# A change to a kernel

A Trainium2 kernel in raw Bass. Each change is traced through the code before it is run; then its result is given, and at the end why.

## The inputs

From the reference program:

~~~python
kernel_name = 'mk_seq_postln_d2_jaxref_r8_37ae21'
~~~

The reference program's inputs, by name, type and shape:

~~~text
L0_attn_x: float32 [4, 1024, 128]
L0_attn_t: float32 [512, 128]
L0_ffn_w_shared_in: float32 [128, 256]
L0_ffn_w_shared_out: float32 [128, 128]
L0_ffn_w1_shared: float32 [128, 256]
L0_ffn_w2: float32 [8, 128, 128]
L0_ffn_w_gate: float32 [128, 8]
L0_ffn_gate_bias: float32 [8]
L1_attn_phazor: float32 [128, 2]
L1_attn_phazor_init: float32 [128, 2]
L1_attn_last_conv_re: float32 [128]
L1_attn_last_conv_im: float32 [128]
L1_ffn_w_shared_in: float32 [128, 256]
L1_ffn_w_shared_out: float32 [128, 128]
L1_ffn_w1_shared: float32 [128, 256]
L1_ffn_w2: float32 [8, 128, 128]
L1_ffn_w_gate: float32 [128, 8]
L1_ffn_gate_bias: float32 [8]
~~~

## The kernel

This version passes the check below. Parts that the changes do not touch are left out, as marked.

~~~python
import numpy as np
import concourse.bass as bass
from concourse import mybir
from contextlib import ExitStack
F32 = mybir.dt.float32
BF16 = mybir.dt.bfloat16
ALU = mybir.AluOpType
ACT = mybir.ActivationFunctionType
AX = mybir.AxisListType
ADD, SUB, MUL = ALU.add, ALU.subtract, ALU.mult
P = 128
BATCH, TIME = 4, 1024
TAPS = 512
CHUNKS = TIME // P
WIDE = BATCH * P
HALF = WIDE // 2
GROUP = 512
TILES = GROUP // P
EXPERTS = 8
# ... lines 20 to 24 left out
HEADS = EXPERTS // 2
UNITS = 2 + 4 * TILES
SCALAR_PAIRS = (0, 1, 2, 3)
# ... lines 28 to 30 left out
def vector_pair(pair):
    return 2 + 2 * HEADS * sum(1 if p in SCALAR_PAIRS else 2 for p in range(pair))
def vector_ops(pair, half, tile):
    return vector_pair(pair) + 2 * HEADS * (half + 1) - 2 + tile + 1
def scalar_ops(pair, tile):
    return 2 * HEADS * SCALAR_PAIRS.index(pair) + HEADS * (tile + 1)
VECTOR_OPS = vector_pair(TILES)
SCALAR_OPS = 2 * HEADS * len(SCALAR_PAIRS)
# ... lines 39 to 67 left out
def constants():
# ... lines 69 to 71 left out
    return {
# ... lines 73 to 76 left out
        "rank": np.tile(np.arange(EXPERTS, 0, -1, dtype=np.float32), (P, 2 * TILES, 1)),
    }
def build(nc, d, out):
    ctx = ExitStack()
    with ctx:
        def sb(name, shape, dt=F32):
            return ctx.enter_context(nc.sbuf_tensor(name, shape, dt))
        def sem(name):
            return ctx.enter_context(nc.semaphore(name))
        xy = sb("xy", [P, CHUNKS, WIDE])
        y_all = xy[:].rearrange("p n (b c) -> p n b c", b=BATCH)
# ... lines 88 to 106 left out
        rank = sb("rank", [P, 2 * TILES, EXPERTS])
# ... lines 108 to 113 left out
        tok1 = sb("tok1", [P, 2, TILES, P])
        x1T = sb("x1T", [P, 2, GROUP])
        tok2 = sb("tok2", [P, 2, TILES, P])
        tok4 = late[0].rearrange("p (g t c) -> p g t c", g=2, t=TILES)
        x2T = sb("x2T", [P, 2, GROUP])
        y = [sb(f"y{l}", [P, 2, TILES, P]) for l in range(2)]
        part = sb("part", [P, 2, HEADS, 2, P])
# ... lines 121 to 125 left out
        NT = 2 * TILES
# ... lines 127 to 130 left out
        NB = [[sb(f"bn{i}_{g}", [P, TILES, 6]) for g in range(2)] for i in range(2)]
        SM = [[sb(f"sm{i}_{g}", [P, TILES, 2]) for g in range(2)] for i in range(2)]
        VE, NM, RS, SH, DM, QM, VR = ([[sb(f"{n}{i}_{g}", [P, TILES]) for g in range(2)] for i in range(2)]
                                      for n in ("ve", "nm", "rs", "shift", "dm", "qm", "vr"))
        stats1, sums1 = sb("stats1", [P, BATCH * NT, 6]), sb("sums1", [P, BATCH * NT, 2])
        nm1, dm1, qm1, vr1, ve1, rs1, sh1 = (sb(n, [P, BATCH, NT])
# ... lines 137 to 140 left out
        phazor, phazor_init, last = sb("phazor", [P, 2]), sb("phazor_init", [P, 2]), sb("last", [P, 2])
# ... lines 142 to 156 left out
        x_loaded = [[sem(f"x_loaded{h}_{n}") for n in range(CHUNKS)] for h in range(2)]
        t_loaded, param_loaded = sem("t_loaded"), sem("param_loaded")
        fwd_loaded = [sem(f"fwd_loaded{i}") for i in range(3)]
        inv_loaded, const_loaded = sem("inv_loaded"), sem("const_loaded")
        weights_loaded = [sem(f"weights_loaded{l}") for l in range(2)]
        set_up = sem("set_up")
        dve_t, fwd_step = sem("dve_t"), [sem(f"fwd_step{h}") for h in range(2)]
        fwd_scaled = sem("fwd_scaled")
        t_block, x_block, t_kept = sem("t_block"), sem("x_block"), sem("t_kept")
        dve_t0 = sem("dve_t0")
        products, spectra, z_block, z_kept = sem("products"), sem("spectra"), sem("z_block"), sem("z_kept")
        dve_inv, pool_inv = sem("dve_inv"), sem("pool_inv")
        pool_col, pool_tab, dve_tab = sem("pool_col"), sem("pool_tab"), sem("dve_tab")
# ... lines 170 to 175 stand in the diff
        gate_done, up_done, silu_done, h_done = (sem(n) for n in ("gate_done", "up_done", "silu_done", "h_done"))
        o_ready, combined, weighed, part_added, y_done = (
            sem(n) for n in ("o_ready", "combined", "weighed", "part_added", "y_done"))
        driven, scanned, turned, added = sem("driven"), sem("scanned"), sem("turned"), sem("added")
        summed = sem("summed")
        tok4_free = [sem(f"tok4_free{g}") for g in range(2)]
        x_dram = d["L0_attn_x"].rearrange("b (n p) c -> p n b c", p=P)
        out_dram = out.rearrange("b (g n p) c -> p b g n c", p=P, g=2)
        T_DVE = ["delta", "re3", "V3", "A", "re1", "re5", "C", "V1", "V5", "Em", "Ep", "Fm", "Fp", "re2", "re4",
# ... lines 185 to 189 left out
        INV_POOL = ["aR", "p", "e", "ep", "y0", "y6"]
        U_READY = {1: "V1", 5: "V5", 3: "V3", 2: "re2", 4: "re4", 0: "k6"}
        def after(steps, name):
            return steps.index(name) + 1
        GATE_STEPS = 19
        LN_STEPS, LN1_STEPS = TILES + 5, NT + 5
# ... lines 196 to 199 left out
        def ch_use(i):
            if isinstance(i, int) and i == 0:
                return {1: (2, 3), 2: (4, 5), 3: (6, 7)}
            if isinstance(i, int) and i == BATCH - 1:
# ... lines 204 to 206 left out
        def norm_number(norm, b, g):
            return {2: (0, b * 4 + g), 3: (0, b * 4 + 2 + g), 4: (1, b * 2 + g + AHEAD)}[norm]
        def early(n):
            return isinstance(n, int) and n < 2
        def double_tables(engine, queue, done, steps, j):
            n, tmp = 1 << j, table_tmp
            r, i_ = powers[:, j, 0:1], powers[:, j, 1:2]
            def tick(ins):
                steps.append(0)
                ins.then_inc(done, 1)
            if steps:
                queue.wait_ge(done, len(steps))
# ... lines 219 to 222 left out
            queue.wait_ge(done, len(steps))
            tick(engine.tensor_tensor(cosT[:, n:2 * n], cosT[:, n:2 * n], tmp[:, 0:n], SUB))
            tick(engine.tensor_tensor(sinT[:, n:2 * n], sinT[:, n:2 * n], tmp[:, 512:512 + n], ADD))
        def forward_transform(engine, queue, half, part):
            tt, scaled = engine.tensor_tensor, []
            def stt(out, a, factor, b, op0, op1):
                if half == 0:
                    return engine.scalar_tensor_tensor(out, a, factor, b, op0, op1)
                k = {0: 0, 1: 1, 2: 4, 3: 6}[part] + len(scaled)
# ... lines 232 to 242 left out
            if part == 0:
# ... lines 244 to 254 left out
            if part == 1:
# ... lines 256 to 266 left out
            if part == 2:
# ... lines 268 to 275 left out
            if part == 3:
# ... lines 277 to 289 left out
        def _(sp):
            sp.dma_start(t_in, d["L0_attn_t"].rearrange("(n p) c -> p n c", p=P)).then_inc(t_loaded, 16)
            for half in range(2):
                b = 2 * half
                for n in (0, 6, 2, 4, 1, 5, 3, 7):
                    sp.dma_start(y_all[:, n, b:b + 2], x_dram[:, n, b:b + 2]).then_inc(x_loaded[half][n], 16)
                if half == 0:
                    sp.dma_start(fwd[:, 2:4], d["fwd"][:, 2:4]).then_inc(fwd_loaded[1], 16)
                    sp.dma_start(fwd[:, 0:5:4], d["fwd"][:, 0:5:4]).then_inc(fwd_loaded[2], 16)
                    sp.dma_start(inv[:], d["inv"]).then_inc(inv_loaded, 16)
                l, w = half, f"L{half}_ffn_"
                sp.dma_start(w_sin[l][:], d[w + "w_shared_in"]).then_inc(weights_loaded[l], 16)
                sp.dma_start(w_rin[l][:], d[w + "w1_shared"]).then_inc(weights_loaded[l], 16)
                sp.dma_start(w_sout[l][:], d[w + "w_shared_out"]).then_inc(weights_loaded[l], 16)
                sp.dma_start(w_exp[l][:], d[w + "w2"].rearrange("e h c -> h e c")).then_inc(weights_loaded[l], 16)
                sp.dma_start(w_gate[l][:], d[w + "w_gate"]).then_inc(weights_loaded[l], 16)
                sp.dma_start(bias[l][:], d[w + "gate_bias"].partition_broadcast(P)).then_inc(weights_loaded[l], 16)
            for g in range(2):
                sp.sem_inc(tok4_free[g], 16)
            sp.sem_inc(dve_ln[1], AHEAD * LN_STEPS)
            sp.sem_inc(pool_ln[1], AHEAD * 3)
            sp.sem_inc(normed[1], AHEAD)
# ... lines 312 to 317 stand in the diff
            store(BATCH - 1)
            for g in range(2):
                sp.wait_ge(tok4_free[g], 16 * (BATCH + 1))
        @block.tensor
        def _(pe):
            mm = nc.tensor.matmul
            def filter_block(i):
                k = ORDER[i]
                if i >= 2:
                    pe.wait_ge(t_kept, i - 1)
                for o in range(2):
                    for q in range(2):
                        last = mm(t_ps[i % 2][:, o * P:(o + 1) * P], fwd[:, k, 2 * o + q, :], t_u[:, k, q, :],
                                  start=(q == 0), stop=(q == 1))
                last.then_inc(t_block, 1)
            def forward_block(half, i):
                k = ORDER[i]
                pe.wait_ge(fwd_step[half], after(FWD, U_READY[k]))
                if half == 1 and i == 0:
                    pe.wait_ge(combined, VECTOR_OPS)
                    pe.wait_ge(weighed, SCALAR_OPS)
                if i >= 3:
                    pe.wait_ge(products, 24 * half + 4 * (i - 2))
                for o in range(2):
                    for q in range(2):
                        last = mm(x_ps[i % 3][o], fwd[:, k, 2 * o + q, :], u[k][q], start=(q == 0), stop=(q == 1))
                last.then_inc(x_block, 1)
            def inverse_block(half, i):
# ... lines 346 to 353 left out
                for o in range(2):
                    for q in range(2):
                        last = mm(x_ps[i % 3][o], inv[:, k, 2 * o + q, :], spec[k][q], start=(q == 0), stop=(q == 1))
                last.then_inc(z_block, 1)
            def channels(norm, b, g):
                if norm == 1:
                    use = g if isinstance(b, int) and b == 0 else ch_use(b - 1)[1][g]
                else:
                    use = ch_use(b)[norm][g]
                if norm == 1:
                    pe.wait_ge(normed1, b * 2 + g + 1)
                else:
                    stage, n = norm_number(norm, b, g)
                    pe.wait_ge(normed[stage], n + 1)
                if not (isinstance(use, int) and use == 0):
                    pe.wait_ge(ch_copied, use)
                for t in range(TILES):
                    last = nc.tensor.transpose(to_ch[:, t * P:(t + 1) * P], (tok1, tok2, tok3)[norm - 1][:, g, t, :],
                                               ident[:])
                last.then_inc(ch_ready, 1)
            def to_tokens(zT, g, ready, count, read, value):
                pe.wait_ge(ready, count)
                pe.wait_ge(read, value)
                for t in range(TILES):
                    last = nc.tensor.transpose(to_tok[:, t * P:(t + 1) * P], zT[:, g, t * P:(t + 1) * P], ident[:])
                last.then_inc(tok_ready, 1)
            def logits(s, l, xT, use, read=None, value=None):
# ... lines 381 to 383 left out
                for t in range(2 * TILES):
                    last = mm(route_ps[:, t * EXPERTS:(t + 1) * EXPERTS],
                              xT[:, t // TILES, (t % TILES) * P:(t % TILES + 1) * P], w_gate[l][:],
                              start=True, stop=True)
                last.then_inc(logits_done, 1)
            def unit_read(n, u):
                pair, half, tile = (u - 2) // 4, (u - 2) // 2 % 2, u % 2
                if u < 2:
                    pe.wait_ge(combined, n * VECTOR_OPS + u + 1)
                elif half == 1 and pair in SCALAR_PAIRS:
                    pe.wait_ge(weighed, n * SCALAR_OPS + scalar_ops(pair, tile))
                else:
                    pe.wait_ge(combined, n * VECTOR_OPS + vector_ops(pair, half, tile))
            def hidden(s, l, xT, unit, use, last=None, odd=False):
# ... lines 398 to 401 left out
                if unit == 2 or unit == 0 and not (isinstance(s, int) and s == 0):
                    pe.wait_ge(h_done, s * 4 + unit - 1)
                elif kind == 1 and isinstance(last, str) and last == "spectra":
# ... lines 405 to 407 left out
                elif kind == 1 and isinstance(last, str):
                    pe.wait_ge(h_done, s * 4 + unit - 3)
                elif kind == 1 and last is not None:
                    unit_read(last, UNITS - 5 + unit)
                    unit_read(last, UNITS - 4 + unit)
                elif kind == 1:
                    pe.wait_ge(z_kept, 12 if isinstance(s, int) and s == 0 else 24)
                mm(gate_ps[:], w[:, 0:P], xT[:, g, :], start=True, stop=True).then_inc(gate_done, 1)
                mm(up_ps[:], w[:, P:2 * P], xT[:, g, :], start=True, stop=True).then_inc(up_done, 1)
            def experts(s, l, odd, hooks, after=None):
# ... lines 418 to 427 left out
                for g in range(2):
                    o = bank(unit)
                    for t in range(TILES):
                        last = mm(o[:, t * P:(t + 1) * P], h_shared[l][:, g, t * P:(t + 1) * P], w_sout[l][:],
                                  start=True, stop=True)
                    last.then_inc(o_ready, 1)
                    unit += 1
                for pair in range(TILES):
                    if pair in hooks:
                        hooks[pair]()
                    for half in range(2):
                        w = w_exp[l][:, half * HEADS:(half + 1) * HEADS, :].rearrange("p e c -> p (e c)")
                        for tile in range(2):
                            g, t = pair // 2, 2 * (pair % 2) + tile
# ... lines 442 to 444 left out
            def tokens3(i, g, s):
                if g == 0:
                    to_tokens(zT, 0, added, i * 2 + 1, dve_gate, s * GATE_STEPS + 1)
                else:
                    to_tokens(zT, 1, added, i * 2 + 2, normed[0], norm_number(3, i, 0)[1] + 1)
            def experts0(i):
                experts(s_next(i), 0, True, {0: lambda: channels(3, i, 0), 2: lambda: channels(3, i, 1)})
                logits(s_next(i) + 1, 1, x3T, ch_use(i)[3][1] + 1, normed[0], norm_number(3, i, 1)[1] + 1)
            def start():
# ... lines 454 to 458 left out
                for unit in range(4):
                    hidden(1, 0, x1T, unit, ch_use(0)[1][1] + 1, last="spectra")
# ... lines 461 to 468 left out
            def body(i, more=True):
                ch = ch_use(i)
                for unit in range(4):
                    hidden(s_mid(i), 1, x3T, unit, i * 6 + 2, last=s_mid(i) - 1, odd=True)
                    if unit == 1:
                        channels(2, i, 0)
                if more:
                    channels(1, i + 1, 0)
                    for unit in range(4):
                        hidden(s_next(i), 0, x1T, unit, ch[1][unit // 2] + 1, last="hidden", odd=True)
# ... lines 479 to 510 left out
            with pe.Fori(1, BATCH - 1) as i:
                body(i)
            body(BATCH - 1, more=False)
            final, use = 2 * BATCH - 1, ch_use(BATCH - 1)[3][0]
            for unit in range(4):
                if unit == 2:
                    channels(3, BATCH - 1, 1)
                    logits(final, 1, x3T, use + 2, normed[0], norm_number(3, BATCH - 1, 1)[1] + 1)
                hidden(final, 1, x3T, unit, use + 1 + unit // 2, last=final - 1)
            experts(final, 1, True, {}, after=final)
        @block.scalar
        def _(act):
            act.dma_start(phazor[:], d["L1_attn_phazor"]).then_inc(param_loaded, 16)
            act.dma_start(phazor_init[:], d["L1_attn_phazor_init"]).then_inc(param_loaded, 16)
            act.dma_start(last[:, 0:1], d["L1_attn_last_conv_re"].rearrange("(p o) -> p o", o=1)).then_inc(param_loaded, 16)
            act.dma_start(last[:, 1:2], d["L1_attn_last_conv_im"].rearrange("(p o) -> p o", o=1)).then_inc(param_loaded, 16)
# ... lines 527 to 532 left out
                nc.scalar.activation(t_spec[:, k], t_ps[i % 2][:, 0:2 * P].rearrange("p (a c) -> p a c", a=2),
                                     ACT.Copy).then_inc(t_kept, 1)
            def keep_inverse(half, i):
                act.wait_ge(z_block, 6 * half + i + 1)
                for o in range(2):
                    nc.scalar.activation(z[ORDER[i]][o], x_ps[i % 3][o], ACT.Copy).then_inc(z_kept, 1)
            def normalise1(b, g):
                act.wait_ge(pool_ln1, (b + 1) * 3)
                for t in range(TILES):
                    chunk = g * TILES + t
# ... lines 543 to 554 stand in the diff
                last.then_inc(normed[stage], 1)
            def copy_channels(xT, g, use):
                act.wait_ge(ch_ready, use + 1)
                nc.scalar.activation(xT[:, g, :], to_ch[:], ACT.Copy).then_inc(ch_copied, 1)
            def silu(s, unit, odd=False, first=False):
                act.wait_ge(gate_done, s * 4 + unit + 1)
                if not (first and unit < 2):
                    act.wait_ge(h_done, s * 4 + unit - 1)
                nc.scalar.activation(sil[:, unit % 2, :], hidden_ps(unit, odd)[0][:], ACT.Silu).then_inc(silu_done, 1)
            def exponentials(s):
                act.wait_ge(dve_gate, s * GATE_STEPS + 3)
                nc.scalar.activation(expo[:], logit[:], ACT.Exp).then_inc(exp_done, 1)
            def weigh(s, l, odd, pair, first=False):
                turn = SCALAR_PAIRS.index(pair)
                act.wait_ge(dve_gate, (s + 1) * GATE_STEPS)
                if not (first and turn < 2):
                    act.wait_ge(y_done, s * len(SCALAR_PAIRS) + turn - 1)
                for tile in range(2):
                    act.wait_ge(o_ready, s * UNITS + 2 + 4 * pair + 2 + tile + 1)
                    for e in range(HEADS, EXPERTS):
                        nc.scalar.activation(part[:, (turn + odd * len(SCALAR_PAIRS)) % 2, e - HEADS, tile, :],
                                             expert_out(odd, 1, tile, e), ACT.Copy,
                                             scale=gate_w[l][:, 2 * pair + tile, e:e + 1]).then_inc(weighed, 1)
            def experts0(i, mid=True):
                s, ch = s_next(i), ch_use(i)
                weigh(s, 0, True, 0)
                copy_channels(x3T, 0, ch[3][0])
                weigh(s, 0, True, 1)
                if mid:
                    normalise(4, i - 1, 0)
                weigh(s, 0, True, 2)
                copy_channels(x3T, 1, ch[3][1])
                if mid:
                    normalise(4, i - 1, 1)
                weigh(s, 0, True, 3)
                normalise(2, i + 1, 0)
            def start():
                ch = ch_use(0)
                weigh(0, 0, False, 0, first=True)
# ... lines 594 to 598 left out
                weigh(0, 0, False, 3)
                copy_channels(x1T, 1, ch[1][1])
                normalise(2, 0, 0)
                copy_channels(x2T, 0, ch[2][0])
                normalise(2, 0, 1)
                copy_channels(x2T, 1, ch[2][1])
                for unit in range(4):
                    silu(1, unit)
                exponentials(1)
                for n in range(BLOCKS):
                    keep_inverse(1, n)
                normalise(3, 0, 0)
                normalise(3, 0, 1)
                experts0(0, mid=False)
            def body(i, more=True):
                ch = ch_use(i)
                exponentials(s_mid(i))
                silu(s_mid(i), 0, odd=True)
                silu(s_mid(i), 1, odd=True)
                copy_channels(x2T, 0, ch[2][0])
                if more:
                    normalise1(i + 1, 0)
                silu(s_mid(i), 2, odd=True)
                silu(s_mid(i), 3, odd=True)
                if more:
# ... lines 624 to 627 left out
                normalise(2, i, 1)
# ... lines 629 to 636 left out
                normalise(3, i, 0)
# ... lines 638 to 642 left out
                normalise(3, i, 1)
# ... lines 644 to 657 left out
            with act.Fori(1, BATCH - 1) as i:
                body(i)
            body(BATCH - 1, more=False)
            final, use = 2 * BATCH - 1, ch_use(BATCH - 1)[3][0]
            silu(final, 0)
            silu(final, 1)
            copy_channels(x3T, 1, use + 1)
            exponentials(final)
            silu(final, 2)
            silu(final, 3)
            for g in range(2):
# ... lines 669 to 676 stand in the diff
            nc.gpsimd.memset(half_neg[:], -0.5).then_inc(set_up, 1)
            nc.gpsimd.memset(eps[:], EPS).then_inc(set_up, 1)
            nc.gpsimd.memset(half_pos[:], 0.5).then_inc(set_up, 1)
            nc.gpsimd.memset(euler[:], float(np.e)).then_inc(set_up, 1)
            pool.wait_ge(param_loaded, 16 * 4)
            pool.wait_ge(set_up, 4)
            def step(ins, n):
                ins.then_inc(pool_col, 1)
                pool.wait_ge(pool_col, n)
# ... lines 686 to 689 left out
            step(ts_(powers[:, 0, 0:2], phazor[:], col[:, 4:5], None, MUL), 5)
            step(ts_(col[:, 5:6], col[:, 3:4], -1.0, None, MUL), 6)
# ... lines 692 to 699 left out
            for j in range(9):
# ... lines 701 to 704 left out
                tick(ts_(powers[:, j + 1, 1:2], r, i_, 2.0, MUL, MUL))
# ... lines 706 to 710 left out
            tick(tt(col[:, 8:9], last[:, 1:2], i_, MUL))
            tick(tt(col[:, 9:10], last[:, 1:2], r, MUL))
            tick(tt(col[:, 12:13], last[:, 0:1], r, MUL))
            tick(tt(col[:, 13:14], last[:, 0:1], i_, MUL))
# ... lines 715 to 723 left out
            def inverse_share(half):
# ... lines 725 to 727 left out
                done, kept = half * len(INV_POOL), 12 * half
# ... lines 729 to 735 left out
                pool.wait_ge(pool_inv, done + after(INV_POOL, "e"))
                tt(ep, e, p, ADD).then_inc(pool_inv, 1)
                pool.wait_ge(pool_inv, done + after(INV_POOL, "ep"))
# ... lines 739 to 747 left out
            def scale_shift(norm, b, g):
                stage, n = norm_number(norm, b, g)
                if not early(n):
                    pool.wait_ge(normed[stage], n - 1)
                pool.wait_ge(dve_ln[stage], (n + 1) * LN_STEPS)
                tt(VE[stage][g][:], VR[stage][g][:], eps[:, 0:TILES], ADD).then_inc(pool_ln[stage], 1)
                pool.wait_ge(pool_ln[stage], n * 3 + 1)
                tt(RS[stage][g][:], VE[stage][g][:], half_neg[:, 0:TILES], ALU.pow).then_inc(pool_ln[stage], 1)
                pool.wait_ge(pool_ln[stage], n * 3 + 2)
                tt(SH[stage][g][:], NM[stage][g][:], RS[stage][g][:], MUL).then_inc(pool_ln[stage], 1)
            def add_parts(s, l, odd, pair):
                turn = SCALAR_PAIRS.index(pair)
                p, done = part[:, (turn + odd * len(SCALAR_PAIRS)) % 2], (s * len(SCALAR_PAIRS) + turn) * 2
                pool.wait_ge(weighed, s * SCALAR_OPS + scalar_ops(pair, 1))
                tt(p[:, 0:2], p[:, 0:2], p[:, 2:4], ADD).then_inc(part_added, 1)
                pool.wait_ge(part_added, done + 1)
                tt(p[:, 0], p[:, 0], p[:, 1], ADD).then_inc(part_added, 1)
                pool.wait_ge(part_added, done + 2)
                pool.wait_ge(combined, s * VECTOR_OPS + vector_ops(pair, 0, 1))
                out_ = y[l][:, pair // 2, 2 * (pair % 2):2 * (pair % 2) + 2, :]
                tt(out_, out_, p[:, 0], ADD).then_inc(y_done, 1)
# ... lines 769 to 773 left out
                else:
                    pool.wait_ge(added, i * 2)
                tt(drive[0][:, lo:hi], x2T[:, g, :], in_re[:, lo:hi], MUL).then_inc(driven, 1)
                tt(drive[1][:, lo:hi], x2T[:, g, :], in_im[:, lo:hi], MUL).then_inc(driven, 1)
            def turn_state(i, g):
                lo, hi = g * GROUP, (g + 1) * GROUP
                pool.wait_ge(scanned, i * 4 + 2 * g + 2)
                tt(drive[0][:, lo:hi], state[0][:, lo:hi], cosT[:, lo:hi], MUL).then_inc(turned, 1)
                tt(drive[1][:, lo:hi], state[1][:, lo:hi], sinT[:, lo:hi], MUL).then_inc(turned, 1)
            def experts0(i, mid=True):
                add_parts(s_next(i), 0, True, 0)
                if mid:
                    scale_shift(4, i - 1, 0)
                add_parts(s_next(i), 0, True, 1)
                if mid:
                    scale_shift(4, i - 1, 1)
                else:
                    scale_shift1(2)
                add_parts(s_next(i), 0, True, 2)
                scale_shift(2, i + 1, 0)
                add_parts(s_next(i), 0, True, 3)
                if not mid:
                    scale_shift1(3)
            def start():
                add_parts(0, 0, False, 0)
                add_parts(0, 0, False, 1)
                add_parts(0, 0, False, 2)
                scale_shift(2, 0, 0)
                add_parts(0, 0, False, 3)
                for n in range(BLOCKS):
                    product_sums(1, n)
                    if n == 1:
                        scale_shift(2, 0, 1)
                    if n == 3:
                        drive_state(0, 0, ch_use(0)[2][0] + 1, first=True)
                drive_state(0, 1, ch_use(0)[2][1] + 1, first=True)
                turn_state(0, 0)
                turn_state(0, 1)
                scale_shift(3, 0, 0)
                inverse_share(1)
                scale_shift(3, 0, 1)
                experts0(0, mid=False)
            def body(i, more=True):
                ch = ch_use(i)
                drive_state(i, 0, ch[2][0] + 1)
                scale_shift(2, i, 1)
                turn_state(i, 0)
                drive_state(i, 1, ch[2][1] + 1)
                if not more:
                    add_parts(s_mid(i), 1, False, 0)
                turn_state(i, 1)
                scale_shift(3, i, 0)
                if more:
                    add_parts(s_mid(i), 1, False, 0)
                add_parts(s_mid(i), 1, False, 1)
                add_parts(s_mid(i), 1, False, 2)
                scale_shift(3, i, 1)
# ... lines 831 to 833 left out
                else:
                    scale_shift(4, i - 1, 0)
                    scale_shift(4, i - 1, 1)
            for n in range(BLOCKS):
                product_sums(0, n)
            inverse_share(0)
            scale_shift1(0)
            scale_shift1(1)
            for quarter in range(4):
                forward_transform(nc.gpsimd, pool, 1, quarter)
            start()
            with pool.Fori(1, BATCH - 1) as i:
# ... lines 846 to 856 stand in the diff
            t = [t_in[:, n, :] for n in range(4)]
            A, C, Em, Ep = (t_w[:, i, :] for i in range(4))
            U = [[t_u[:, k, i, :] for i in range(2)] for k in range(BLOCKS)]
            dve.wait_ge(t_loaded, 16)
            ts_(t[0][0:1, :], t[0][0:1, :], 1.0, None, ADD).then_inc(dve_t, 1)
            dve.wait_ge(dve_t, after(T_DVE, "delta"))
            tt(U[3][0], t[0], t[2], SUB).then_inc(dve_t, 1)
            tt(U[3][1], t[1], t[3], SUB).then_inc(dve_t, 1)
            stt(A, t[2], 0.5, t[0], MUL, ADD).then_inc(dve_t, 1)
# ... lines 866 to 881 left out
            def keep_filter0():
# ... lines 883 to 887 left out
                ts_(t_spec[:, 0, 1, :], ti, bin0[:, 1:2], None, MUL).then_inc(dve_t0, 1)
                ts_(t_spec0[:, 1, :], ti, bin0[:, 0:1], None, MUL).then_inc(dve_t0, 1)
# ... lines 890 to 959 left out
            def moments1(b):
# ... lines 961 to 964 left out
                done = b * LN1_STEPS + NT
                dve.wait_ge(dve_ln1, done)
                tt(sums, even, odd, ADD).then_inc(dve_ln1, 1)
                tt(dm1[:, b], even[:, :, 0], odd[:, :, 0], SUB).then_inc(dve_ln1, 1)
                dve.wait_ge(dve_ln1, done + 1)
                ts_(nm1[:, b], sums[:, :, 0], -0.5, None, MUL).then_inc(dve_ln1, 1)
                dve.wait_ge(dve_ln1, done + 2)
                stt(qm1[:, b], dm1[:, b], 0.25, dm1[:, b], MUL, MUL).then_inc(dve_ln1, 1)
                dve.wait_ge(dve_ln1, done + 4)
                stt(vr1[:, b], sums[:, :, 1], 1.0 / P, qm1[:, b], MUL, ADD).then_inc(dve_ln1, 1)
            def moments(norm, b, g, s=None):
                stage, n = norm_number(norm, b, g)
                if norm == 3:
                    dve.wait_ge(tok_ready, b * 2 + g + 1)
                else:
                    dve.wait_ge(y_done, s * len(SCALAR_PAIRS) + sum(p // 2 <= g for p in SCALAR_PAIRS))
                    if g == 1:
                        dve.wait_ge(combined, (s + 1) * VECTOR_OPS)
                for t_ in range(TILES):
                    if norm == 3:
                        source = to_tok[:, t_ * P:(t_ + 1) * P]
                    else:
                        source = y[norm // 2 - 1][:, g, t_, :]
                    nc.vector.bn_stats(NB[stage][g][:, t_, :], source).then_inc(dve_ln[stage], 1)
                done = n * LN_STEPS
                even, odd = NB[stage][g][:, :, 1:3], NB[stage][g][:, :, 4:6]
                dve.wait_ge(dve_ln[stage], done + 4)
                tt(SM[stage][g][:], even, odd, ADD).then_inc(dve_ln[stage], 1)
                tt(DM[stage][g][:], even[:, :, 0], odd[:, :, 0], SUB).then_inc(dve_ln[stage], 1)
                if not early(n):
                    dve.wait_ge(pool_ln[stage], (n - 1) * 3)
                dve.wait_ge(dve_ln[stage], done + 5)
                ts_(NM[stage][g][:], SM[stage][g][:, :, 0], -0.5, None, MUL).then_inc(dve_ln[stage], 1)
                dve.wait_ge(dve_ln[stage], done + 6)
                stt(QM[stage][g][:], DM[stage][g][:], 0.25, DM[stage][g][:], MUL, MUL).then_inc(dve_ln[stage], 1)
                dve.wait_ge(dve_ln[stage], done + 8)
                stt(VR[stage][g][:], SM[stage][g][:, :, 1], 1.0 / P, QM[stage][g][:], MUL,
                    ADD).then_inc(dve_ln[stage], 1)
# ... lines 1003 to 1021 left out
            def route_pick(s, i, values):
                done = s * GATE_STEPS + 7 + 6 * i
                dve.wait_ge(dve_gate, done)
                tt(key[:], values[:], spread(peak2[:]), ALU.is_equal).then_inc(dve_gate, 1)
                dve.wait_ge(dve_gate, done + 1)
                tt(key[:], key[:], rank[:], MUL).then_inc(dve_gate, 1)
                dve.wait_ge(dve_gate, done + 2)
                nc.vector.tensor_reduce(top[:], key[:], AX.X, ALU.max).then_inc(dve_gate, 1)
                dve.wait_ge(dve_gate, done + 3)
# ... lines 1031 to 1041 left out
            def route(s, l, part):
                if part == 0:
                    route_softmax(s)
                elif part == 1:
                    route_pick(s, 0, prob)
                elif part == 2:
                    route_rest(s)
                elif part == 3:
                    route_pick(s, 1, rest)
                elif part == 4:
# ... lines 1052 to 1058 left out
            def start_sum(s, l, odd, g, x, norm=None):
                dve.wait_ge(o_ready, s * UNITS + g + 1)
                if norm is not None:
                    dve.wait_ge(normed[norm[0]], norm[1] + 1)
                tt(y[l][:, g], o_ps[(g + 2 * odd) % 4][:].rearrange("p (t c) -> p t c", t=TILES), x[:, g],
                   ADD).then_inc(combined, 1)
            def combine(s, l, odd, pair):
                if pair == 0:
                    dve.wait_ge(dve_gate, (s + 1) * GATE_STEPS)
                done = vector_pair(pair)
                for half in range(1 if pair in SCALAR_PAIRS else 2):
                    for e in range(half * HEADS, (half + 1) * HEADS):
                        for tile in range(2):
                            if e % HEADS == 0:
                                dve.wait_ge(o_ready, s * UNITS + 2 + 4 * pair + 2 * half + tile + 1)
                            if e == 0:
                                dve.wait_ge(combined, s * VECTOR_OPS + 2)
                            else:
                                dve.wait_ge(combined, s * VECTOR_OPS + done - 1)
                            sum_ = y[l][:, pair // 2, 2 * (pair % 2) + tile, :]
# ... lines 1079 to 1084 stand in the diff
                    dve.wait_ge(driven, i * 4 + 2 * g + part + 1)
                    start = col[:, 10 + part:11 + part] if g == 0 else state[part][:, lo - 1:lo]
                    nc.vector.tensor_tensor_scan(state[part][:, lo:hi], col[:, 6:7].to_broadcast([P, GROUP]),
                                                 drive[part][:, lo:hi], start, MUL, ADD).then_inc(scanned, 1)
            def add_state(i, g):
                lo, hi = g * GROUP, (g + 1) * GROUP
                dve.wait_ge(turned, i * 4 + 2 * g + 2)
                tt(drive[0][:, lo:hi], drive[0][:, lo:hi], drive[1][:, lo:hi], SUB).then_inc(summed, 1)
                dve.wait_ge(summed, i * 2 + g + 1)
# ... lines 1094 to 1102 left out
            def input_factors():
                tmp = table_tmp
                pr, pi = phazor_init[:, 0:1], phazor_init[:, 1:2]
                dve.wait_ge(dve_tab, len(table_steps))
                table_tick(ts_(in_re[:], cosT[:], pr, None, MUL))
                table_tick(ts_(in_im[:], cosT[:], pi, None, MUL))
                table_tick(ts_(tmp, sinT[:], pr, None, MUL))
                dve.wait_ge(dve_tab, len(table_steps) - 2)
                table_tick(stt(in_re[:], sinT[:], pi, in_re[:], MUL, ADD))
                dve.wait_ge(dve_tab, len(table_steps) - 1)
                table_tick(tt(in_im[:], in_im[:], tmp, SUB))
                assert len(table_steps) == DVE_TAB_STEPS, len(table_steps)
            def experts0(i, mid=True):
                s = s_next(i)
                for g in range(2):
                    start_sum(s, 0, True, g, tok1, norm_number(2, i, g))
                combine(s, 0, True, 0)
                if mid:
                    moments(4, i - 1, 0, s_mid(i))
                    moments(4, i - 1, 1, s_mid(i))
                combine(s, 0, True, 1)
                if not mid:
                    moments1(2)
                combine(s, 0, True, 2)
                if not mid:
                    moments1(3)
                moments(2, i + 1, 0, s)
                combine(s, 0, True, 3)
                route_shift(s + 1, 1)
            def start():
                for g in range(2):
                    start_sum(0, 0, False, g, tok1)
                combine(0, 0, False, 0)
                combine(0, 0, False, 1)
                combine(0, 0, False, 2)
                moments(2, 0, 0, 0)
                combine(0, 0, False, 3)
                input_factors()
                for n in range(BLOCKS):
                    multiply_spectra(1, n)
                    if n == 1:
                        moments(2, 0, 1, 0)
                for unit in range(4):
                    hidden(1, 0, unit)
                    if unit == 1:
                        scan_state(0, 0)
                route_shift(1, 0)
                scan_state(0, 1)
                add_state(0, 0)
                route(1, 0, 0)
                add_state(0, 1)
                for part in range(1, 5):
                    route(1, 0, part)
                moments(3, 0, 0)
                inverse_transform(1)
                dve.wait_ge(pool_inv, 2 * len(INV_POOL))
                dve.wait_ge(dve_inv, 2 * len(INV_DVE))
                moments(3, 0, 1)
                experts0(0, mid=False)
            def body(i, more=True):
                hidden(s_mid(i), 1, 0, odd=True)
                hidden(s_mid(i), 1, 1, odd=True)
                moments(2, i, 1, s_mid(i) - 1)
                hidden(s_mid(i), 1, 2, odd=True)
                route(s_mid(i), 1, 0)
                route(s_mid(i), 1, 1)
                hidden(s_mid(i), 1, 3, odd=True)
                scan_state(i, 0)
                route(s_mid(i), 1, 2)
                if more:
# ... lines 1173 to 1183 left out
                for g in range(2):
                    start_sum(s_mid(i), 1, False, g, tok3, norm_number(4, i - 2, g))
                if more:
                    moments(3, i, 0)
# ... lines 1188 to 1198 left out
                else:
                    moments(3, i, 0)
                    add_state(i, 1)
                combine(s_mid(i), 1, False, 2)
                moments(3, i, 1)
                combine(s_mid(i), 1, False, 3)
                if more:
                    route(s_next(i), 0, 3)
                    route(s_next(i), 0, 4)
                    experts0(i)
# ... lines 1209 to 1216 stand in the diff
                multiply_spectra(0, n)
            inverse_transform(0)
            dve.wait_ge(pool_inv, len(INV_POOL))
            dve.wait_ge(dve_inv, len(INV_DVE))
            moments1(0)
            moments1(1)
            large_tables()
            dve.wait_ge(weights_loaded[0], 16 * 6)
            route_shift(0, 0)
# ... lines 1226 to 1231 left out
            with dve.Fori(1, BATCH - 1) as i:
                body(i)
            body(BATCH - 1, more=False)
            final = 2 * BATCH - 1
            hidden(final, 1, 0)
            hidden(final, 1, 1)
            route_shift(final, 1)
            route(final, 1, 0)
            route(final, 1, 1)
            hidden(final, 1, 2)
            route(final, 1, 2)
            hidden(final, 1, 3)
            route(final, 1, 3)
            route(final, 1, 4)
            for g in range(2):
                start_sum(final, 1, True, g, tok3, norm_number(4, BATCH - 2, g))
            for pair in range(4):
# ... lines 1249 to 1255 stand in the diff
          "L1_ffn_w_gate", "L1_ffn_gate_bias"]
def kernel(**inputs):
    import concourse.bacc as bacc
    from concourse.bass_utils import run_bass_kernel_spmd
    nc = bacc.Bacc("TRN2", target_bir_lowering=False, num_devices=1)
    arrays, aps = {}, {}
    for name, value in [(n, inputs[n]) for n in INPUTS] + list(constants().items()):
        a = np.ascontiguousarray(value)
        arrays[f"in_{name}"] = a
        aps[name] = nc.dram_tensor(f"in_{name}", a.shape, mybir.dt.from_np(a.dtype), kind="ExternalInput").ap()
    out = nc.dram_tensor("out_0", (BATCH, TIME, P), F32, kind="ExternalOutput").ap()
# ... lines 1267 to 1269 left out
~~~

## The check

Each version is built for the chip and then run in the instruction-level simulator with its race detector on. The run must end, and the outputs must be finite and agree with the reference within bounds. A version can fail by a data race, a semaphore race, a deadlock, NaN or inf, wrong values, a read of memory that it has not written, or a refusal by the build. The simulator fills memory that was never written with NaN and refuses most reads of bytes that still belong to an earlier tile. The race detector takes semaphore waits and drains, with what follows from them, as order. Queue order serves between TensorE's matmuls and transposes, except in the row-tile case below; on another engine it does not order a compute instruction's write after an earlier compute instruction's read, whatever the distance. It also counts as data races, when nothing orders them, two engines on one PSUM bank and 32-partition quadrant, reads included; two matmuls from different row tiles of one tiling mode into one bank and quadrant; and two Pool instructions in which different Q7 cores both read or both write the same 16 partitions, the cores being counted from each operand's start partition. A wait on an engine's compute instruction covers its earlier compute instructions. Most reads of SBUF or PSUM bytes last written under another tensor's name are refused, padding included.

## Change 1, to the kernel above

~~~diff
--- before.py
+++ after.py
@@ -170,6 +170,7 @@
         dve_ln = [sem(f"dve_ln_set{i}") for i in range(2)]
         pool_ln = [sem(f"pool_ln_set{i}") for i in range(2)]
         normed = [sem(f"normed_set{i}") for i in range(2)]
+        normed_last = sem("normed_last")
         dve_ln1, pool_ln1, normed1 = sem("dve_ln1"), sem("pool_ln1"), sem("normed1")
         tok_ready, ch_ready, ch_copied = sem("tok_ready"), sem("ch_ready"), sem("ch_copied")
         logits_done, dve_gate, exp_done = (sem(n) for n in ("logits_done", "dve_gate", "exp_done"))
@@ -312,6 +313,8 @@
             def store(b):
                 for g in range(2):
                     sp.wait_ge(normed[1], norm_number(4, b, g)[1] + 1)
+                    if isinstance(b, int) and g == 1:
+                        sp.wait_ge(normed_last, 1)
                     sp.dma_start(out_dram[:, b, g], tok4[:, g]).then_inc(tok4_free[g], 16)
             with sp.Fori(1, BATCH) as i:
                 store(i - 1)
@@ -543,12 +546,12 @@
                     last = nc.scalar.activation(tok1[:, g, t, :], y_all[:, chunk, b, :], ACT.Identity,
                                                 bias=sh1[:, b, chunk:chunk + 1], scale=rs1[:, b, chunk:chunk + 1])
                 last.then_inc(normed1, 1)
-            def normalise(norm, b, g):
+            def normalise(norm, b, g, tiles=TILES):
                 stage, n = norm_number(norm, b, g)
                 if norm == 4:
                     act.wait_ge(tok4_free[g], (b + 1) * 16)
                 act.wait_ge(pool_ln[stage], (n + 1) * 3)
-                for t in range(TILES):
+                for t in range(tiles):
                     source = {2: y[0][:, g, t, :], 3: to_tok[:, t * P:(t + 1) * P], 4: y[1][:, g, t, :]}[norm]
                     last = nc.scalar.activation((tok2, tok3, tok4)[norm - 2][:, g, t, :], source, ACT.Identity,
                                                 bias=SH[stage][g][:, t:t + 1], scale=RS[stage][g][:, t:t + 1])
@@ -669,8 +672,8 @@
                 normalise(4, BATCH - 2, g)
             for pair in SCALAR_PAIRS:
                 weigh(final, 1, True, pair)
-            for g in range(2):
-                normalise(4, BATCH - 1, g)
+            normalise(4, BATCH - 1, 0)
+            normalise(4, BATCH - 1, 1, tiles=2)
         @block.gpsimd
         def _(pool):
             tt, ts_ = nc.gpsimd.tensor_tensor, nc.gpsimd.tensor_scalar
@@ -846,11 +849,10 @@
                 body(i)
             body(BATCH - 1, more=False)
             final = 2 * BATCH - 1
-            for pair in range(4):
-                if pair == 3:
-                    scale_shift(4, BATCH - 1, 0)
+            for pair in range(3):
                 add_parts(final, 1, True, pair)
-            scale_shift(4, BATCH - 1, 1)
+            for g in range(2):
+                scale_shift(4, BATCH - 1, g)
         @block.vector
         def _(dve):
             tt, ts_, stt = nc.vector.tensor_tensor, nc.vector.tensor_scalar, nc.vector.scalar_tensor_tensor
@@ -1079,6 +1081,26 @@
                             stt(sum_, expert_out(odd, half, tile, e), gate_w[l][:, 2 * pair + tile, e:e + 1], sum_,
                                 MUL, ADD).then_inc(combined, 1)
                             done += 1
+            def add_last_parts(s):
+                p, done = part[:, (SCALAR_PAIRS.index(3) + len(SCALAR_PAIRS)) % 2], (s + 1) * 2 * len(SCALAR_PAIRS) - 2
+                for tile in range(2):
+                    dve.wait_ge(weighed, s * SCALAR_OPS + scalar_ops(3, tile))
+                    tt(p[:, 0:2, tile], p[:, 0:2, tile], p[:, 2:4, tile], ADD).then_inc(part_added, 1)
+                    dve.wait_ge(part_added, done + 3 * tile + 1)
+                    tt(p[:, 0, tile], p[:, 0, tile], p[:, 1, tile], ADD).then_inc(part_added, 1)
+                    dve.wait_ge(part_added, done + 3 * tile + 2)
+                    dve.wait_ge(combined, s * VECTOR_OPS + vector_ops(3, 0, tile))
+                    out_ = y[1][:, 1, 2 + tile, :]
+                    tt(out_, out_, p[:, 0, tile], ADD).then_inc((part_added, y_done)[tile], 1)
+                dve.wait_ge(part_added, done + 3)
+            def normalise_last(b):
+                stage, n = norm_number(4, b, 1)
+                dve.wait_ge(tok4_free[1], (b + 1) * 16)
+                dve.wait_ge(pool_ln[stage], (n + 1) * 3)
+                for t_ in range(2, TILES):
+                    last = ts_(tok4[:, 1, t_, :], y[1][:, 1, t_, :], RS[stage][1][:, t_:t_ + 1],
+                               SH[stage][1][:, t_:t_ + 1], MUL, ADD)
+                last.then_inc(normed_last, 1)
             def scan_state(i, g):
                 lo, hi = g * GROUP, (g + 1) * GROUP
                 for part in range(2):
@@ -1209,8 +1231,8 @@
                 else:
                     moments(4, i - 1, 0, s_mid(i))
                     moments(4, i - 1, 1, s_mid(i))
-            for part in range(4):
-                forward_transform(nc.vector, dve, 0, part)
+            for quarter in range(4):
+                forward_transform(nc.vector, dve, 0, quarter)
             for n in range(BLOCKS):
                 if n == BLOCKS - 1:
                     keep_filter0()
@@ -1249,7 +1271,9 @@
                 combine(final, 1, True, pair)
                 if pair == 2:
                     moments(4, BATCH - 1, 0, final)
+            add_last_parts(final)
             moments(4, BATCH - 1, 1, final)
+            normalise_last(BATCH - 1)
 INPUTS = ["L0_attn_x", "L0_attn_t", "L0_ffn_w_shared_in", "L0_ffn_w_shared_out", "L0_ffn_w1_shared", "L0_ffn_w2",
           "L0_ffn_w_gate", "L0_ffn_gate_bias", "L1_attn_phazor", "L1_attn_phazor_init", "L1_attn_last_conv_re",
           "L1_attn_last_conv_im", "L1_ffn_w_shared_in", "L1_ffn_w_shared_out", "L1_ffn_w1_shared", "L1_ffn_w2",
~~~

### Trace

1. The hunks in order.
- Hunk 1 adds semaphore `normed_last`.
- Hunk 2 makes `store` with an integer `b` also wait on `normed_last >= 1` for g == 1.
- Hunk 3 gives `normalise` a `tiles` count.
- Hunk 4 limits the last ScalarE `normalise(4, 3, 1)` to tiles 0 and 1 of `tok4`.
- Hunk 5 has Pool run `add_parts(final, ...)` for pairs 0 to 2 only, then both `scale_shift` calls.
- Hunk 6 adds `add_last_parts` (VectorE on `part`, `y[1]`; semaphores `part_added`, `y_done`) and `normalise_last` (VectorE on `tok4`).
- Hunk 7 renames a loop variable.
- Hunk 8 calls the two new functions around the last `moments`.

2. Constants. HEADS = 4 and SCALAR_PAIRS has four entries. So `vector_pair(p)` = 2 + 8p, VECTOR_OPS = 34, SCALAR_OPS = 32, and final s = 7. `scalar_ops(3, 0)` = 28 and `scalar_ops(3, 1)` = 32. `weigh` runs tile outermost with four heads each, so 28 covers tile 0 of pair 3. `vector_ops(3, 0, 0)` = 33 and `vector_ops(3, 0, 1)` = 34. `combine` starts pair 3 at 26 and alternates tiles, so e = 3 gives 33 for tile 0 and 34 for tile 1. These counts agree.

3. Does the slot of `part` match? `weigh` uses (3 + 1*4) % 2 = 1, and the new code uses (3 + 4) % 2 = 1. `p` is [P, 4, 2, P], so `p[:, 0:2, tile]` and `p[:, 2:4, tile]` are both [P, 2, P]. Slot 1 was last used by pair 1. ScalarE's pair 3 waits `y_done >= 28 + 3 - 1 = 30`, which is Pool's finish of pair 1, and VectorE waits on `weighed`. The bytes are ordered.

4. Numbers of `part_added`. Pool's pair `turn` takes `done = (s*4 + turn)*2`: for s = 7, pair 0 ends at 58, pair 1 at 60, pair 2 at 62. The new `done` is 8*8 - 2 = 62. Tile 0 makes 63, 64 and, with the third add, 65. Tile 1 makes 66 and 67, and its last add goes to `y_done`. The waits are 63, 64, 66, 67, then 65. The arithmetic is exact if Pool's 62 arrives first.

5. Is Pool's 62 ordered before VectorE's first increment? Before that increment VectorE has waited for:
- `weighed >= 7*32 + 28 = 252`, from ScalarE's pair 3 tile 0. ScalarE had waited for `y_done >= 30`, so only Pool's pairs 0 and 1 are known finished, with `part_added` at 60.
- `moments(4, 3, 0, 7)`, which waits `y_done >= 28 + 2 = 30`, the same two pairs. Its `pool_ln` wait of `(n - 1)*3` names an older `scale_shift`.
- `combine(..., 3)`, which waits on `o_ready` and `combined`. The printed PE side waits on `combined` and `weighed` in `unit_read`, fed by VectorE and ScalarE. The bank lines at 418-427 and 442-444 are left out.
No printed wait names Pool's pair 2.

6. Pool's pair 2 meanwhile. It waits `weighed >= 7*32 + 24 = 248`, issues the first add, and waits `part_added >= 61`. Suppose Pool is still in that first add when ScalarE finishes the next four products. VectorE sees 252, adds `p[:, 0:2, 0]` and raises `part_added` from 60 to 61. Pool's wait for 61 is then met by VectorE's increment while its own first add is unfinished. Pool's second add reads `p[:, 0]` and `p[:, 1]`, which that first add writes. The Trainium skill's GPSIMD page says consecutive Pool instructions are no barrier between cores and asks for a wait on the producer's completion; this wait no longer proves that.

7. Can timing remove it? Pool's two adds are long relative to nothing that holds VectorE back: the other engines pass pair 3 without Pool. Even if the simulated order happens to be Pool first, no semaphore relation orders VectorE's increment after Pool's wait for 61. The same holds for Pool's wait of 62. VectorE's own waits are sound in value: 63 needs both Pool increments plus its own first, since no more exist yet. That orders only what comes afterwards.

8. Does `y_done` share the trouble? Pool supplies 29, 30, 31 and VectorE the fourth. VectorE's increment follows `weighed >= 256`, hence ScalarE's wait of 30, and its own wait of 30 lies earlier. The last `moments` needs 28 + 4 = 32, which needs all four. That semaphore closes.

9. `moments(4, 3, 1)` reads `y[1][:, 1]`. Tile 2's add is covered by `part_added`, tile 3's by `y_done`, and Pool's tiles 0 and 1 by `y_done` 32. Nothing is missing there.

10. `normalise_last`: `tok4_free[1] >= 64` is the initial 16 plus stores 0 to 2. `pool_ln` of `(n + 1)*3` covers RS and SH. Both scalars are fp32 [P, 1] operands, which VectorE accepts. ScalarE writes tiles 0 and 1 while VectorE writes 2 and 3, disjoint bytes in SBUF. The store waits for both; the loop stores use a symbolic `b`, and only `store(3)` waits on `normed_last`.

11. Deadlock: Pool's `scale_shift(4, 3, 0)` needs `moments` of g = 0, which needs only pairs 0 and 1. g = 1 needs VectorE's own add and Pool's pair 2. No cycle appears. The renamed `quarter` is equivalent.

12. Weighing. The counts, shapes and stores hold. The fault is the shared `part_added`: Pool's waits for 61 and 62 in the final pair 2 can be met by VectorE's pair 3 increment, with no printed ordering. A stale read in `part` would be its consequence, so the semaphore race is met first. The forecast is a semaphore race.

Verdict before the run: it fails with a semaphore race (chance of passing: 6 in 100).

### Result

The version failed with a semaphore race.

~~~text
SemaphoreRace: DVE (I-4456) increments semaphore 166:part_added from 62 to 63 and is not ordered after Pool (I-2622)'s wait for it >= 61, which can be met by Pool (I-2620) (incremented it to 61) and also by this update: on hardware the wait may pass after either.
~~~

## Trying a fix

Steps 5 and 6 found it: DVE I-4456 is `add_last_parts` raising `part_added` from 62 to 63, unordered against Pool's wait for 61 in pair 2, which I-2620 should meet. VectorE must first wait `y_done >= 31`, raised by Pool after both waits; `moments` needs that pair anyway.

~~~diff
--- before.py
+++ after.py
@@ -1084,4 +1084,5 @@
             def add_last_parts(s):
                 p, done = part[:, (SCALAR_PAIRS.index(3) + len(SCALAR_PAIRS)) % 2], (s + 1) * 2 * len(SCALAR_PAIRS) - 2
+                dve.wait_ge(y_done, s * len(SCALAR_PAIRS) + SCALAR_PAIRS.index(3))
                 for tile in range(2):
                     dve.wait_ge(weighed, s * SCALAR_OPS + scalar_ops(3, tile))
~~~

For s = 7 the new wait is for 31, which only Pool's pair 2 can supply, because VectorE's own `y_done` increment comes later. Pool issues it after its waits for 61 and 62, so all VectorE increments of `part_added` follow both. No cycle arises: pair 2 needs only earlier `weighed` and `combined` counts. The remaining risk is a second fault hidden behind this one, in `normalise_last` or the left-out lines around `tok4`. Chance of passing: 88 in 100.

The patched version passed the check.

The run confirms that the wait for 31 removes the race and that no second fault shows; the patched version was not run on a chip. It cures by a real order, but gives up the overlap of VectorE's pair 3 adds with Pool's pair 2. A semaphore of its own would need no such order. "needs only earlier `weighed` and `combined` counts" is false: pair 2 also waits for its own `part_added`.

## Why change 1 failed

The deciding rule is the message's: another engine's increment that can meet a wait must be ordered after that wait, or after the increments it counts. Before the change Pool alone raised `part_added` in the printed lines, so its own program order protected the waits.

The message says the wait may pass early on hardware. Whether data would go wrong is unclear: both Pool adds start at the same partition, and the Trainium skill's GPSIMD page describes stale reads only across different cores.

The trace in hindsight. Steps 5 and 6 decided it, and their counts hold.

Step 6 repeats the page's warning that consecutive Pool instructions are no barrier between cores, but leaves out its limit: the stale read is of partitions that a different core wrote, and both adds start at the same partition. So the stale read that step 12 names as the consequence is not shown. Step 7's "the other engines pass pair 3 without Pool" is too wide: ScalarE's pair 3 waits for `y_done >= 30`, which Pool raises in pair 1; it is Pool's pair 2 that it does not need.

Step 5 noted the left-out bank lines; the message settles that they gave no order. The pass of the patched version agrees with steps 3, 4, 8, 9, 10 and 11, in the simulator only. The trace named no second fault, and the run showed none.

To carry over. When part of a sequence moves to another engine but keeps incrementing the old engine's counter, check that each of its increments that could meet a wait of the old engine is ordered after that wait, or after the increments which that wait counts, not merely that the totals come out right.
